# A change to a kernel

A Trainium2 kernel in raw Bass. Each change is traced through the code before it is run; then its result is given, and at the end why.

## The inputs

From the reference program:

~~~python
kernel_name = 'mk_cond_resid_d2_seqx_r4_7a098a'
~~~

The reference program's inputs, by name, type and shape:

~~~text
x: float32 [8, 256, 256]
cond_8: float32 [8, 8]
L0_cond_W_base: float32 [256, 256]
L0_cond_b_base: float32 [256]
L0_cond_As: float32 [8, 16, 256]
L0_cond_Bs: float32 [8, 256, 16]
L1_cond_skill_gate: float32 [8, 256, 1024]
L1_cond_skill_up: float32 [8, 256, 1024]
L1_cond_skill_down: float32 [8, 1024, 256]
L1_cond_shared_gate: float32 [256, 1024]
L1_cond_shared_up: float32 [256, 1024]
L1_cond_shared_down: float32 [1024, 256]
~~~

## The kernel

This version passes the check below. Lines that stand in the diff are not repeated here, as marked.

~~~python
from contextlib import ExitStack
import concourse.bass as bass
from concourse import mybir
def cond_resid_kernel(nc, x, small, base_wT, experts, shared, outT, B, E):
    F32, F32R, BF16, U32 = mybir.dt.float32, mybir.dt.float32r, mybir.dt.bfloat16, mybir.dt.uint32
    ALU, ACT, AX = mybir.AluOpType, mybir.ActivationFunctionType, mybir.AxisListType
    P = 128
    H, T = x.shape[0] // B, x.shape[1]
    KH = H // P
    ITEMS = 2
    PT = ITEMS * T
    IC = KH * T
    PAIRS = B // ITEMS
    CHUNKS = shared.shape[0] // P
    CW = shared.shape[1]
    QUARTERS = experts.shape[0] // (E * P)
    QC = CHUNKS // QUARTERS
    QW = QC * CW
    ROUTED = ITEMS * 2 * QUARTERS
    PER_S = ROUTED // CHUNKS
    STEPS = CHUNKS + ROUTED
# ... lines 22 to 30 stand in the diff
    RAW = 4
# ... lines 32 to 46 stand in the diff
        def sb(name, shape, dt=F32):
            return ctx.enter_context(nc.sbuf_tensor(name, shape, dt))
        def sem(name):
            return ctx.enter_context(nc.semaphore(name))
# ... lines 51 to 70 stand in the diff
        top_e = sb("top_e", [P, B, TOP], U32)
        share, share_mix, route_w = (sb(n, [P, B, 2]) for n in ("share", "share_mix", "route_w"))
        idle = sb("idle", [P, T], BF16)
        s_raw = sb("s_raw", [P, CW])
        s_hi, s_lo = sb("s_hi", [P, CHUNKS, CW], F32R), sb("s_lo", [P, CHUNKS, CW], F32R)
        w_raw = sb("w_raw", [P, RAW, QW])
        w_hi, w_lo = sb("w_hi", [P, SPLIT, QW], F32R), sb("w_lo", [P, SPLIT, QW], F32R)
        gelu = sb("gelu", [P, 2, PT])
        hid = sb("hid", [P, 2, PT])
        sb("hid_offset", [P, 48])
        hid_hi, hid_lo = sb("hid_hi", [P, HB, PT], F32R), sb("hid_lo", [P, HB, PT], F32R)
        y = sb("y", [P, KH, PT])
        def bank(name):
            return ctx.enter_context(nc.psum_tensor(name, [P, PT], F32))
        gate_ps = [bank(f"gate_ps{i}") for i in range(2)]
        up_ps = [bank(f"up_ps{i}") for i in range(2)]
# ... lines 87 to 95 stand in the diff
        routing = sem("routing")
        shifted_exp = sem("shifted_exp")
        top_done = sem("top_done")
        chosen = sem("chosen")
# ... lines 100 to 111 stand in the diff
        hid_done, hid_hi_done, hid_lo_done = sem("hid_done"), sem("hid_hi_done"), sem("hid_lo_done")
        down_done = sem("down_done")
        out_ready = sem("out_ready")
        y_done = sem("y_done")
        y_stored = [sem(f"y_stored{m}") for m in range(KH)]
        last_y_done, last_y_stored = sem("last_y_done"), sem("last_y_stored")
        x_v = x.rearrange("(b k p) t -> p (b k) t", p=P, k=KH)
        outT_v = outT.rearrange("(k p) t -> p k t", p=P)
        def out_of(it, i, m):
# ... lines 121 to 126 stand in the diff
            return tile[:, cols(parity(it) * (ITEMS * IC) + i * IC, IC)]
        def x1_chunk(tile, it, i, k):
            return tile[:, cols(parity(it) * (ITEMS * IC) + i * IC + k * T, T)]
        def x1_pair(tile, it, k):
            v = tile[:].rearrange("p (n t) -> p n t", t=T)
            start = parity(it) * (ITEMS * KH) + k
            if isinstance(start, int):
                return v[:, start:start + (ITEMS - 1) * KH + 1:KH, :]
            return v[:, bass.DynSlice(start, ITEMS, KH), :]
        def cols(start, n):
            return slice(start, start + n) if isinstance(start, int) else bass.ds(start, n)
        block = ctx.enter_context(nc.Block())
        @block.sync
# ... lines 140 to 153 stand in the diff
                    sp.dma_start(outT_v[:, m, cols(it * PT, PT)], y[:, m, :]).then_inc(y_stored[m], 16)
            def load_pair(it, first=False, last=False):
                for r in range(ROUTED):
                    if r == RAW + AHEAD and not first:
                        store_y(it - 1)
                    if r == RAW and not last:
# ... lines 160 to 181 stand in the diff
            load_pair(PAIRS - 1, last=True)
            last = (PAIRS - 1) * PT
            sp.wait_ge(last_y_done, KH)
            sp.dma_start(outT_v[:, :, last:last + T], y[:, :, 0:T]).then_inc(last_y_stored, 16)
            for m in range(KH):
                sp.wait_ge(last_y_done, KH + m + 1)
                sp.dma_start(outT_v[:, m, last + T:last + PT], y[:, m, T:PT]).then_inc(last_y_stored, 16)
            for m in range(KH):
                sp.wait_ge(y_stored[m], 16 * (PAIRS - 1))
            sp.wait_ge(last_y_stored, 16 * (1 + KH))
        @block.gpsimd
# ... lines 193 to 206 stand in the diff
                if earlier(it):
                    act.wait_ge(lora_ready, it * ITEMS)
# ... lines 209 to 217 stand in the diff
                act.wait_ge(w0_done, it * ITEMS + (i + 1))
                if earlier(it):
                    act.wait_ge(l0_ready, it * ITEMS)
                nc.scalar.activation(w0_hi[:, i, :], w0[:, i, :], ACT.Copy).then_inc(w0_hi_done, 1)
# ... lines 222 to 249 stand in the diff
                    if not first or s >= HB:
                        act.wait_ge(down_done, it * STEPS + (s - HB + 1))
                    nc.scalar.activation(hid_hi[:, s % HB, :], hid[:, s % 2, :], ACT.Copy).then_inc(hid_hi_done, 1)
                    if not last:
                        for i in range(ITEMS):
                            if s == X_STEP + i:
                                mixed_b_part(it + 1, i)
                                x_part(it + 1, i)
                            if s == W_STEP + i:
                                w0_part(it + 1, i)
                            if s == X1_STEP + i:
# ... lines 261 to 283 stand in the diff
            pair(PAIRS - 1, last=True)
        @block.vector
        def _(dve):
            route_n = [0]
            def link(ins):
                route_n[0] += 1
                ins.then_inc(routing, 1)
                dve.wait_ge(routing, route_n[0])
            def over_e(t):
                return t[:].broadcast_to([P, B, E])
            def route_shift():
                link(nc.vector.tensor_reduce(top_logit[:], logits, AX.X, ALU.max))
                link(nc.vector.tensor_tensor(shifted[:], logits, over_e(top_logit), ALU.subtract))
            def softmax():
                dve.wait_ge(shifted_exp, 1)
                link(nc.vector.tensor_reduce(total[:], shifted[:], AX.X, ALU.add))
                link(nc.vector.reciprocal(total[:], total[:]))
                link(nc.vector.tensor_tensor(prob[:], shifted[:], over_e(total), ALU.mult))
            def choose(items):
                for b in items:
                    nc.vector.max(top[:, b, :], prob[:, b, :]).then_inc(top_done, 1)
                for b in items:
                    dve.wait_ge(top_done, b + 1)
                    nc.vector.max_index(top_e[:, b, :], top[:, b, :], prob[:, b, :]).then_inc(chosen, 1)
            def weigh():
                link(nc.vector.tensor_tensor(both[:], top[:, :, 0:1], top[:, :, 1:2], ALU.add))
                link(nc.vector.reciprocal(both[:], both[:]))
                link(nc.vector.tensor_tensor(share[:], top[:, :, 0:2], both[:].broadcast_to([P, B, 2]), ALU.mult))
                link(nc.vector.tensor_scalar(share_mix[:], share[:], 1.0 - MIX, None, ALU.mult))
                link(nc.vector.scalar_tensor_tensor(route_w[:], share[:], MIX, share_mix[:], ALU.mult, ALU.add))
            weight_of = route_w[:].rearrange("p b n -> p (b n)")
            def lo_part(out, value, hi):
                return nc.vector.tensor_tensor(out, value, hi.bitcast(F32), ALU.subtract)
            def x_part(it, i):
# ... lines 318 to 333 stand in the diff
            def w0_part(it, i):
                dve.wait_ge(w0_hi_done, it * ITEMS + (i + 1))
                lo_part(w0_lo[:, i, :], w0[:, i, :], w0_hi[:, i, :]).then_inc(w0_lo_done, 1)
            def x1_make(it, i):
                dve.wait_ge(l0_ready, it * ITEMS + (i + 1))
                for m in range(KH):
# ... lines 340 to 352 stand in the diff
            def last_residual(i, m):
                it = PAIRS - 1
                if i < ITEMS - 1:
                    dve.wait_ge(down_done, it * STEPS + LAST_OF_FIRST_ITEM + 1)
                elif m < KH - 1:
                    dve.wait_ge(out_ready, it * (KH - 1) + (m + 1))
                else:
                    dve.wait_ge(down_done, it * STEPS + STEPS)
                if i == 0:
                    dve.wait_ge(y_stored[m], 16 * it)
                nc.vector.tensor_tensor(y[:, m, i * T:(i + 1) * T], out_of(it, i, m), x1_chunk(x1, it, i, m), ALU.add) \
                  .then_inc(last_y_done, 1)
            def residual(it, m):
                if m < KH - 1:
                    dve.wait_ge(out_ready, it * (KH - 1) + (m + 1))
                else:
                    dve.wait_ge(down_done, it * STEPS + STEPS)
                if earlier(it):
                    dve.wait_ge(y_stored[m], 16 * it)
                nc.vector.tensor_tensor(y[:, m, :].rearrange("p (i t) -> p i t", t=T),
# ... lines 373 to 381 stand in the diff
                        ins = nc.vector.tensor_tensor(hid[:, s % 2, :], gelu[:, s % 2, :], up_ps[s % 2][:], ALU.mult)
                    else:
                        w = weight_of[:, cols(it * 4 + n // QUARTERS, 1)]
                        ins = nc.vector.scalar_tensor_tensor(hid[:, s % 2, :], gelu[:, s % 2, :], w, up_ps[s % 2][:],
                                                             ALU.mult, ALU.mult)
                    ins.then_inc(hid_done, 1)
# ... lines 388 to 396 stand in the diff
                        quarter_part(it + 1, n + AHEAD - ROUTED)
                    dve.wait_ge(hid_hi_done, it * STEPS + (s + 1))
                    lo_part(hid_lo[:, s % HB, :], hid[:, s % 2, :], hid_hi[:, s % HB, :]).then_inc(hid_lo_done, 1)
# ... lines 400 to 406 stand in the diff
                                w0_make(it + 1, i)
                                w0_part(it + 1, i)
# ... lines 409 to 440 stand in the diff
            pair(PAIRS - 1, last=True)
            for i in range(ITEMS):
                for m in range(KH):
                    last_residual(i, m)
        @block.tensor
        def _(pe):
            def product(out, w, x, start, stop, items_share_bank=False):
                (wh, wl), (xh, xl) = w, x
                nc.tensor.matmul(out, wl, xh, start=start, stop=False, skip_group_check=items_share_bank)
                nc.tensor.matmul(out, wh, xl, start=False, stop=False, skip_group_check=items_share_bank)
                return nc.tensor.matmul(out, wh, xh, start=False, stop=stop, skip_group_check=items_share_bank)
            def lora(it):
                if earlier(it):
                    pe.wait_ge(x1_done, it * ITEMS)
                for i in range(ITEMS):
                    pe.wait_ge(mixed_b_hi_done, it * ITEMS + (i + 1))
                    pe.wait_ge(mixed_b_lo_done, it * ITEMS + (i + 1))
                    b = slice(i * H, (i + 1) * H)
                    for k in range(KH):
                        a = slice(k * P, (k + 1) * P)
                        ins = product(l0_ps[i][:, k * H:(k + 1) * H], (a_hi[:, a], a_lo[:, a]),
                                      (mixed_b_hi[:, b], mixed_b_lo[:, b]), True, True)
                    ins.then_inc(lora_ready, 1)
# ... lines 464 to 470 stand in the diff
                        for k in range(KH):
                            w = slice(k * H + m * P, k * H + (m + 1) * P)
                            c = slice(i * IC + k * T, i * IC + (k + 1) * T)
                            ins = product(l0_ps[i][:, m * T:(m + 1) * T], (w0_hi[:, i, w], w0_lo[:, i, w]),
# ... lines 475 to 481 stand in the diff
                         lambda k, i=i: (x1_chunk(x1_hi, it, i, k), x1_chunk(x1_lo, it, i, k))) for i in range(ITEMS)]
                i = n // (2 * QUARTERS)
                return w_hi[:, n % SPLIT, :], w_lo[:, n % SPLIT, :], [
# ... lines 485 to 512 stand in the diff
                    for ps, which, ready in ((gate_ps, GATE, gate_ready), (up_ps, UP, up_ready)):
                        for k in range(KH):
                            w = slice(which + k * P, which + (k + 1) * P)
                            ins = product(ps[0][:, i * T:(i + 1) * T], (s_hi[:, 0, w], s_lo[:, 0, w]),
                                          (x1_chunk(x1_hi, 0, i, k), x1_chunk(x1_lo, 0, i, k)), k == 0, k == KH - 1)
# ... lines 518 to 524 stand in the diff
                    hi, lo = s_hi[:, n, :], s_lo[:, n, :]
                    products = [(0, i * T, i) for i in range(ITEMS)]
                else:
                    i = n // (2 * QUARTERS)
                    hi, lo = w_hi[:, n % SPLIT, :], w_lo[:, n % SPLIT, :]
                    products = [(c * CW, c * T, i) for c in range(QC)]
                for m in range(KH):
                    if s == 0 and earlier(it):
                        pe.wait_ge(y_done, it * KH + (m + 1 - KH))
                    for n, (chunk, from_col, i) in enumerate(products):
                        w = slice(chunk + DOWN + m * P, chunk + DOWN + (m + 1) * P)
                        h = slice(from_col, from_col + T)
                        ins = product(out_of(it, i, m), (hi[:, w], lo[:, w]),
                                      (hid_hi[:, s % HB, h], hid_lo[:, s % HB, h]),
                                      s == 0 and (n == 0 or it == PAIRS - 1), False,
                                      items_share_bank=True)
                    if m == KH - 1:
                        ins.then_inc(down_done, 1)
                    elif s == STEPS - 1:
                        ins.then_inc(out_ready, 1)
            def pair(it, first=False, last=False):
                for s in range(STEPS):
                    if first and s == 0:
                        first_gate_up()
                    else:
                        gate_up(it, s, first)
                    if s >= LAG:
                        down(it, s - LAG)
                    elif not first:
                        down(it - 1, s - LAG + STEPS)
                    if not last:
                        if s == LORA_STEP:
                            lora(it + 1)
                        if s == L0_STEP:
                            layer0(it + 1)
            def keep_busy(n):
                for _ in range(n):
                    nc.tensor.matmul(out_ps[0][:, 0:T], idle[:, 0:P], idle[:], start=True, stop=True)
            pe.wait_ge(idle_set, 1)
            keep_busy(WARM)
            pe.wait_ge(a_hi_done, 1)
            pe.wait_ge(a_lo_done, 1)
# ... lines 567 to 572 stand in the diff
            pair(PAIRS - 1, last=True)
            for s in range(STEPS - LAG, STEPS):
                down(PAIRS - 1, s)
def kernel(**inputs):
    import numpy as np
    import concourse.bacc as bacc
    from concourse.bass_utils import run_bass_kernel_spmd
    P = 128
    a = {k: np.asarray(v) for k, v in inputs.items()}
    B, T, H = a["x"].shape
    E, R, C = a["L0_cond_As"].shape
    I = a["L1_cond_shared_gate"].shape[1]
    K, CH, QUARTERS = H // P, I // P, 4
    def chunks(gate, up, down):
        n = gate.shape[0]
        g, u = (w.reshape(n, K, P, CH, P).transpose(0, 3, 2, 1, 4).reshape(n, CH, P, K * P) for w in (gate, up))
        return np.concatenate([g, u, down.reshape(n, CH, P, H)], axis=3)
    w = chunks(a["L1_cond_skill_gate"], a["L1_cond_skill_up"], a["L1_cond_skill_down"])
    QC = CH // QUARTERS
    w = w.reshape(E, QUARTERS, QC, P, 3 * H).transpose(0, 1, 3, 2, 4).reshape(E * QUARTERS * P, QC * 3 * H)
    s = chunks(*(a[f"L1_cond_shared_{n}"][None] for n in ("gate", "up", "down"))).reshape(CH * P, 3 * H)
# ... lines 594 to 603 stand in the diff
        "experts": w,
        "shared": s,
    }
    arrays = {k: np.ascontiguousarray(v) for k, v in arrays.items()}
    nc = bacc.Bacc("TRN2", target_bir_lowering=False, num_devices=1)
    args = [nc.dram_tensor(k, v.shape, mybir.dt.from_np(v.dtype), kind="ExternalInput").ap()
            for k, v in arrays.items()]
    out = nc.dram_tensor("outT", (H, B * T), mybir.dt.float32, kind="ExternalOutput").ap()
    cond_resid_kernel(nc, *args, out, B, E)
    r = run_bass_kernel_spmd(nc, [arrays], core_ids=[0])
    return np.ascontiguousarray(r.results[0]["outT"].T).reshape(B, T, H)
~~~

## The check

Each version is built for the chip and then run in the instruction-level simulator with its race detector on. The run must end, and the outputs must be finite and agree with the reference within bounds. A version can fail by a data race, a semaphore race, a deadlock, NaN or inf, wrong values, a read of memory that it has not written, or a refusal by the build. The simulator fills memory that was never written with NaN and refuses most reads of bytes that still belong to an earlier tile. The race detector takes semaphore waits and drains, with what follows from them, as order. Queue order serves between TensorE's matmuls and transposes, except in the row-tile case below; on another engine it does not order a compute instruction's write after an earlier compute instruction's read, whatever the distance. It also counts as data races, when nothing orders them, two engines on one PSUM bank and 32-partition quadrant, reads included; two matmuls from different row tiles of one tiling mode into one bank and quadrant; and two Pool instructions in which different Q7 cores both read or both write the same 16 partitions, the cores being counted from each operand's start partition. A wait on an engine's compute instruction covers its earlier compute instructions. Most reads of SBUF or PSUM bytes last written under another tensor's name are refused, padding included.

## Change 1, to the kernel above

~~~diff
--- before.py
+++ after.py
@@ -22,9 +22,9 @@
     LORA_SCALE = 32.0 / 16.0
     MIX = 1.0 / 12.0
     GATE, UP, DOWN = 0, H, 2 * H
-    BIAS_AT, MIX_AT, LOGITS_AT = 0, KH, KH + B
-    A_AT = LOGITS_AT + B * E
-    B_AT = A_AT + H
+    MIX_AT, A_AT, BIAS_AT = 0, B, B + H
+    LOGITS_AT = BIAS_AT + KH
+    B_AT = LOGITS_AT + B * E
     assert small.shape == (P, B_AT + H) and PT == 512 and QC * T == PT and CW == 3 * H
     LAG = 2
     HB = 3
@@ -32,15 +32,21 @@
     SPLIT = 4
     AHEAD = 2
     TOP = 8
-    WARM, WARM_BETWEEN = 18, 28
+    WARM, WARM_BETWEEN, WARM_LAYER0 = 16, 10, 16
     X_STEP, LORA_STEP, W_STEP, L0_STEP, X1_STEP = 3, 6, 8, 11, 13
-    def step_of(r):
-        return (PER_S + 1) * (r // PER_S) + 1 + r % PER_S
+    def kinds_of(it):
+        return FIRST_KINDS if isinstance(it, int) and it == 0 else KINDS
+    def step_of(it, r):
+        return kinds_of(it).index((False, r))
     def earlier(it):
         return not isinstance(it, int) or it >= 1
     KINDS = []
     for j in range(CHUNKS):
         KINDS += [(True, j)] + [(False, j * PER_S + i) for i in range(PER_S)]
+    FIRST_KINDS = [(True, 0), (True, 1)]
+    for j in range(CHUNKS):
+        FIRST_KINDS += [(False, j * PER_S + i) for i in range(PER_S)] + [(True, j + 2)] * (j + 2 < CHUNKS)
+    assert len(KINDS) == len(FIRST_KINDS) == STEPS
     LAST_OF_FIRST_ITEM = max(s for s, (is_shared, n) in enumerate(KINDS) if is_shared or n < 2 * QUARTERS)
     ctx = ExitStack()
     with ctx:
@@ -51,20 +57,19 @@
         x_in = sb("x_in", [P, ITEMS * IC])
         x_hi, x_lo = sb("x_hi", [P, ITEMS * IC], F32R), sb("x_lo", [P, ITEMS * IC], F32R)
         small_in = sb("small_in", [P, B_AT + H])
-        bias, mix = small_in[:, BIAS_AT:MIX_AT], sb("mix", [P, B])
-        a_raw, b_raw = small_in[:, A_AT:B_AT], small_in[:, B_AT:B_AT + H]
+        bias, mix = small_in[:, BIAS_AT:LOGITS_AT], sb("mix", [P, B])
+        a_raw, b_raw = small_in[:, A_AT:BIAS_AT], small_in[:, B_AT:B_AT + H]
         sb("a_offset", [P, 16])
         a_hi, a_lo = sb("a_hi", [P, H], F32R), sb("a_lo", [P, H], F32R)
         sb("mixed_b_offset", [P, 48])
         mixed_b_hi, mixed_b_lo = sb("mixed_b_hi", [P, 2 * H], F32R), sb("mixed_b_lo", [P, 2 * H], F32R)
         base = sb("base", [P, KH * H])
         w0 = sb("w0", [P, 2, KH * H])
-        mixed_b = w0[:, 0, :]
         w0_hi, w0_lo = sb("w0_hi", [P, 2, KH * H], F32R), sb("w0_lo", [P, 2, KH * H], F32R)
         x1 = sb("x1", [P, 2 * ITEMS * IC])
         x1_hi, x1_lo = sb("x1_hi", [P, 2 * ITEMS * IC], F32R), sb("x1_lo", [P, 2 * ITEMS * IC], F32R)
         table = sb("table", [P, 4])
-        logits = small_in[:, LOGITS_AT:A_AT].rearrange("p (b e) -> p b e", e=E)
+        logits = small_in[:, LOGITS_AT:B_AT].rearrange("p (b e) -> p b e", e=E)
         shifted, prob = sb("shifted", [P, B, E]), sb("prob", [P, B, E])
         top_logit, total, both = (sb(n, [P, B, 1]) for n in ("top_logit", "total", "both"))
         top = sb("top", [P, B, TOP])
@@ -87,9 +92,12 @@
         out_ps = [bank(f"out_ps{m}") for m in range(KH)]
         l0_ps = [bank(f"l0_ps{i}") for i in range(ITEMS)]
         small_loaded = sem("small_loaded")
+        a_loaded = sem("a_loaded")
         base_loaded = sem("base_loaded")
+        first_x_loaded = [sem(f"first_x_loaded{i}") for i in range(ITEMS)]
         x_loaded = sem("x_loaded")
         s_loaded = sem("s_loaded")
+        first_half_w_loaded = sem("first_half_w_loaded")
         w_loaded = [sem(f"w_loaded{i}") for i in range(RAW)]
         idle_set = sem("idle_set")
         table_set = sem("table_set")
@@ -100,12 +108,15 @@
         mix_scaled = sem("mix_scaled")
         a_hi_done, a_lo_done = sem("a_hi_done"), sem("a_lo_done")
         x_hi_done, x_lo_done = sem("x_hi_done"), sem("x_lo_done")
-        mixed_b_done = sem("mixed_b_done")
+        first_x_lo_done = sem("first_x_lo_done")
         mixed_b_hi_done, mixed_b_lo_done = sem("mixed_b_hi_done"), sem("mixed_b_lo_done")
         lora_ready = sem("lora_ready")
         w0_done, w0_hi_done, w0_lo_done = sem("w0_done"), sem("w0_hi_done"), sem("w0_lo_done")
         l0_ready = sem("l0_ready")
+        first_half_x1_done = sem("first_half_x1_done")
         x1_done, x1_hi_done, x1_lo_done = sem("x1_done"), sem("x1_hi_done"), sem("x1_lo_done")
+        first_s_lo_done = sem("first_s_lo_done")
+        first_half_w_hi_done, first_half_w_lo_done = sem("first_half_w_hi_done"), sem("first_half_w_lo_done")
         s_hi_done, s_lo_done = sem("s_hi_done"), sem("s_lo_done")
         w_hi_done, w_lo_done = sem("w_hi_done"), sem("w_lo_done")
         gate_ready, up_ready, gelu_done = sem("gate_ready"), sem("up_ready"), sem("gelu_done")
@@ -121,6 +132,8 @@
             if isinstance(it, int) and it == PAIRS - 1 and i == ITEMS - 1:
                 return l0_ps[m][:, 0:T]
             return out_ps[m][:, i * T:(i + 1) * T]
+        def s_raw_of(j):
+            return w_raw[:, RAW - 1, 0:CW] if j == 1 else s_raw[:]
         def parity(it):
             return it % 2 if isinstance(it, int) else it & 1
         def x1_item(tile, it, i):
@@ -140,14 +153,18 @@
         def _(sp):
             numbers = top_e[:].rearrange("p b n -> p (b n)")
             def load_x(it):
-                if earlier(it):
-                    sp.wait_ge(x1_done, it * ITEMS)
+                sp.wait_ge(x1_done, it * ITEMS)
                 sp.dma_start(x_in[:].rearrange("p (n t) -> p n t", t=T),
                              x_v[:, cols(it * (ITEMS * KH), ITEMS * KH), :]).then_inc(x_loaded, 16)
+            def load_first_x(i):
+                sp.dma_start(x_in[:, i * IC:(i + 1) * IC].rearrange("p (k t) -> p k t", t=T),
+                             x_v[:, i * KH:(i + 1) * KH, :]).then_inc(first_x_loaded[i], 16)
             def load_shared(j):
-                if j >= 1:
-                    sp.wait_ge(s_lo_done, j)
-                sp.dma_start(s_raw[:], shared[j * P:(j + 1) * P, :]).then_inc(s_loaded, 16)
+                if j == 2:
+                    sp.wait_ge(first_s_lo_done, 1)
+                elif j >= 3:
+                    sp.wait_ge(s_lo_done, j - 1)
+                sp.dma_start(s_raw_of(j), shared[j * P:(j + 1) * P, :]).then_inc(s_loaded, 16)
             def store_y(it):
                 for m in range(KH):
                     sp.wait_ge(y_done, it * KH + (m + 1))
@@ -160,22 +177,34 @@
                         load_x(it + 1)
                     item, choice = r // (2 * QUARTERS), r // QUARTERS % 2
                     if r % QUARTERS == 0:
-                        if first:
-                            sp.wait_ge(chosen, ITEMS if r == 0 else B)
+                        if first and r == 0:
+                            sp.wait_ge(chosen, 1)
+                        elif first and item > 0:
+                            sp.wait_ge(chosen, B)
                         e = sp.value_load(numbers[0:1, cols(it * (ITEMS * TOP) + item * TOP + choice, 1)],
                                           min_val=0, max_val=E - 1)
                         row = sp.snap(e * (QUARTERS * P))
                     if not first or r >= RAW:
                         sp.wait_ge(w_lo_done, it * ROUTED + (r - RAW + 1))
-                    sp.dma_start(w_raw[:, r % RAW, :], experts[bass.ds(row + (r % QUARTERS) * P, P), :]) \
-                      .then_inc(w_loaded[r % RAW], 16)
-                    if first and r % PER_S == PER_S - 1 and 1 + r // PER_S < CHUNKS:
-                        load_shared(1 + r // PER_S)
-            sp.dma_start(small_in[:], small).then_inc(small_loaded, 16)
-            load_x(0)
+                    elif r == RAW - 1:
+                        sp.wait_ge(s_lo_done, 1)
+                    if first and r == 0:
+                        sp.dma_start(w_raw[:, 0, 0:CW], experts[bass.ds(row, P), 0:CW]) \
+                          .then_inc(first_half_w_loaded, 16)
+                        sp.dma_start(w_raw[:, 0, CW:QW], experts[bass.ds(row, P), CW:QW]).then_inc(w_loaded[0], 16)
+                    else:
+                        sp.dma_start(w_raw[:, r % RAW, :], experts[bass.ds(row + (r % QUARTERS) * P, P), :]) \
+                          .then_inc(w_loaded[r % RAW], 16)
+                    if first and r % PER_S == PER_S - 1 and 2 + r // PER_S < CHUNKS:
+                        load_shared(2 + r // PER_S)
+            sp.dma_start(small_in[:, 0:BIAS_AT], small[:, 0:BIAS_AT]).then_inc(a_loaded, 16)
+            sp.dma_start(small_in[:, BIAS_AT:], small[:, BIAS_AT:]).then_inc(small_loaded, 16)
             sp.dma_start(base[:].rearrange("p (k n) -> p k n", k=KH), base_wT.rearrange("(k p) n -> p k n", p=P)) \
               .then_inc(base_loaded, 16)
+            for i in range(ITEMS):
+                load_first_x(i)
             load_shared(0)
+            load_shared(1)
             load_pair(0, first=True)
             with sp.Fori(1, PAIRS - 1) as it:
                 load_pair(it)
@@ -193,14 +222,13 @@
         def _(pool):
             nc.gpsimd.memset(table[:], 0.0).then_inc(table_set, 1)
             nc.gpsimd.memset(idle[:], 0.0).then_inc(idle_set, 1)
-            for i in range(ITEMS):
-                pool.wait_ge(x_hi_done, i + 1)
-                c = slice(i * IC, (i + 1) * IC)
-                nc.gpsimd.tensor_tensor(x_lo[:, c], x_in[:, c], x_hi[:, c].bitcast(F32), ALU.subtract) \
-                  .then_inc(x_lo_done, 1)
+            pool.wait_ge(x_hi_done, 1)
+            nc.gpsimd.tensor_tensor(x_lo[:, 0:IC], x_in[:, 0:IC], x_hi[:, 0:IC].bitcast(F32), ALU.subtract) \
+              .then_inc(first_x_lo_done, 1)
             pool.wait_ge(s_hi_done, 1)
+            pool.wait_ge(routing, 5)
             nc.gpsimd.tensor_tensor(s_lo[:, 0, :], s_raw[:], s_hi[:, 0, :].bitcast(F32), ALU.subtract) \
-              .then_inc(s_lo_done, 1)
+              .then_inc(first_s_lo_done, 1)
         @block.scalar
         def _(act):
             def mixed_b_part(it, i):
@@ -209,9 +237,11 @@
                 nc.scalar.activation(mixed_b_hi[:, i * H:(i + 1) * H], b_raw, ACT.Copy,
                                      scale=mix[:, cols(it * ITEMS + i, 1)]).then_inc(mixed_b_hi_done, 1)
             def x_part(it, i):
-                act.wait_ge(x_loaded, 16 * (it + 1))
                 if earlier(it):
+                    act.wait_ge(x_loaded, 16 * it)
                     act.wait_ge(l0_ready, it * ITEMS)
+                else:
+                    act.wait_ge(first_x_loaded[i], 16)
                 nc.scalar.activation(x_hi[:, i * IC:(i + 1) * IC], x_in[:, i * IC:(i + 1) * IC], ACT.Copy) \
                   .then_inc(x_hi_done, 1)
             def w0_part(it, i):
@@ -222,28 +252,45 @@
             def x1_part(it, i):
                 act.wait_ge(x1_done, it * ITEMS + (i + 1))
                 nc.scalar.activation(x1_item(x1_hi, it, i), x1_item(x1, it, i), ACT.Copy).then_inc(x1_hi_done, 1)
+            def first_x1_part(i):
+                for k in range(KH):
+                    act.wait_ge(x1_done if k == KH - 1 else first_half_x1_done, i + 1)
+                    ins = nc.scalar.activation(x1_chunk(x1_hi, 0, i, k), x1_chunk(x1, 0, i, k), ACT.Copy)
+                ins.then_inc(x1_hi_done, 1)
             def shared_part(j):
                 act.wait_ge(s_loaded, 16 * (j + 1))
-                nc.scalar.activation(s_hi[:, j, :], s_raw[:], ACT.Copy).then_inc(s_hi_done, 1)
+                nc.scalar.activation(s_hi[:, j, :], s_raw_of(j), ACT.Copy).then_inc(s_hi_done, 1)
+            def first_quarter_part():
+                act.wait_ge(first_half_w_loaded, 16)
+                nc.scalar.activation(w_hi[:, 0, 0:CW], w_raw[:, 0, 0:CW], ACT.Copy).then_inc(first_half_w_hi_done, 1)
+                act.wait_ge(w_loaded[0], 16)
+                nc.scalar.activation(w_hi[:, 0, CW:QW], w_raw[:, 0, CW:QW], ACT.Copy).then_inc(w_hi_done, 1)
             def quarter_part(it, r, known_free=False):
                 act.wait_ge(w_loaded[r % RAW], it * (16 * ROUTED // RAW) + 16 * (r // RAW + 1))
                 if r >= SPLIT:
-                    act.wait_ge(down_done, it * STEPS + (step_of(r - SPLIT) + 1))
+                    act.wait_ge(down_done, it * STEPS + (step_of(it, r - SPLIT) + 1))
                 elif not known_free:
-                    act.wait_ge(down_done, it * STEPS + (step_of(r - SPLIT + ROUTED) + 1 - STEPS))
+                    act.wait_ge(down_done, it * STEPS + (step_of(it - 1, r - SPLIT + ROUTED) + 1 - STEPS))
                 nc.scalar.activation(w_hi[:, r % SPLIT, :], w_raw[:, r % RAW, :], ACT.Copy).then_inc(w_hi_done, 1)
             def pair(it, first=False, last=False):
-                for s, (is_shared, n) in enumerate(KINDS):
+                for s, (is_shared, n) in enumerate(kinds_of(it)):
                     act.wait_ge(gate_ready, it * STEPS + (s + 1))
                     if not first or s >= 2:
                         act.wait_ge(hid_done, it * STEPS + (s - 1))
                     nc.scalar.activation(gelu[:, s % 2, :], gate_ps[s % 2][:], ACT.Gelu_apprx_tanh) \
                       .then_inc(gelu_done, 1)
-                    if is_shared:
-                        if first and n + 1 < CHUNKS:
-                            shared_part(n + 1)
+                    if first and s == 0:
+                        first_quarter_part()
+                    elif first and s + AHEAD < STEPS:
+                        next_shared, next_n = FIRST_KINDS[s + AHEAD]
+                        if next_shared:
+                            shared_part(next_n)
+                        else:
+                            quarter_part(it, next_n, known_free=True)
+                    elif is_shared:
+                        pass
                     elif n + AHEAD < ROUTED:
-                        quarter_part(it, n + AHEAD, known_free=first)
+                        quarter_part(it, n + AHEAD)
                     elif not last:
                         quarter_part(it + 1, n + AHEAD - ROUTED)
                     act.wait_ge(hid_done, it * STEPS + (s + 1))
@@ -261,23 +308,23 @@
                                 x1_part(it + 1, i)
             act.wait_ge(table_set, 1)
             nc.scalar.activation(table[:, 0:1], table[:, 1:2], ACT.Exp)
-            act.wait_ge(small_loaded, 16)
+            act.wait_ge(a_loaded, 16)
             nc.scalar.activation(a_hi[:], a_raw, ACT.Copy).then_inc(a_hi_done, 1)
             act.wait_ge(mix_scaled, 1)
+            act.wait_ge(small_loaded, 16)
             for i in range(ITEMS):
                 mixed_b_part(0, i)
             x_part(0, 0)
             act.wait_ge(routing, 2)
             nc.scalar.activation(shifted[:], shifted[:], ACT.Exp).then_inc(shifted_exp, 1)
+            for i in range(ITEMS):
+                w0_part(0, i)
             x_part(0, 1)
-            for i in range(ITEMS):
-                w0_part(0, i)
             shared_part(0)
             nc.scalar.activation(table[:, 2:3], table[:, 3:4], ACT.Gelu_apprx_tanh)
-            x1_part(0, 0)
-            quarter_part(0, 0, known_free=True)
-            x1_part(0, 1)
-            quarter_part(0, 1, known_free=True)
+            for i in range(ITEMS):
+                first_x1_part(i)
+            shared_part(1)
             pair(0, first=True)
             with act.Fori(1, PAIRS - 1) as it:
                 pair(it)
@@ -318,16 +365,12 @@
                 dve.wait_ge(x_hi_done, it * ITEMS + (i + 1))
                 c = slice(i * IC, (i + 1) * IC)
                 lo_part(x_lo[:, c], x_in[:, c], x_hi[:, c]).then_inc(x_lo_done, 1)
-            def mixed_b_make(it, i):
-                if earlier(it):
-                    dve.wait_ge(w0_hi_done, it * ITEMS)
-                nc.vector.tensor_scalar(mixed_b[:, i * H:(i + 1) * H], b_raw, mix[:, cols(it * ITEMS + i, 1)], None,
-                                        ALU.mult).then_inc(mixed_b_done, 1)
             def mixed_b_part(it, i):
-                dve.wait_ge(mixed_b_done, it * ITEMS + (i + 1))
                 dve.wait_ge(mixed_b_hi_done, it * ITEMS + (i + 1))
                 c = slice(i * H, (i + 1) * H)
-                lo_part(mixed_b_lo[:, c], mixed_b[:, c], mixed_b_hi[:, c]).then_inc(mixed_b_lo_done, 1)
+                nc.vector.scalar_tensor_tensor(mixed_b_lo[:, c], b_raw, mix[:, cols(it * ITEMS + i, 1)],
+                                               mixed_b_hi[:, c].bitcast(F32), ALU.mult, ALU.subtract) \
+                  .then_inc(mixed_b_lo_done, 1)
             def w0_make(it, i):
                 dve.wait_ge(lora_ready, it * ITEMS + (i + 1))
                 nc.vector.tensor_tensor(w0[:, i, :], l0_ps[i][:], base[:], ALU.add).then_inc(w0_done, 1)
@@ -340,13 +383,21 @@
                     ins = nc.vector.scalar_tensor_tensor(
                         x1_chunk(x1, it, i, m), l0_ps[i][:, m * T:(m + 1) * T], bias[:, m:m + 1],
                         x_in[:, i * IC + m * T:i * IC + (m + 1) * T], ALU.add, ALU.add)
-                ins.then_inc(x1_done, 1)
+                    if m == KH - 1:
+                        ins.then_inc(x1_done, 1)
+                    elif not earlier(it):
+                        ins.then_inc(first_half_x1_done, 1)
             def x1_part(it, i):
                 dve.wait_ge(x1_hi_done, it * ITEMS + (i + 1))
                 lo_part(x1_item(x1_lo, it, i), x1_item(x1, it, i), x1_item(x1_hi, it, i)).then_inc(x1_lo_done, 1)
             def shared_part(j):
                 dve.wait_ge(s_hi_done, j + 1)
-                lo_part(s_lo[:, j, :], s_raw[:], s_hi[:, j, :]).then_inc(s_lo_done, 1)
+                lo_part(s_lo[:, j, :], s_raw_of(j), s_hi[:, j, :]).then_inc(s_lo_done, 1)
+            def first_quarter_part():
+                dve.wait_ge(first_half_w_hi_done, 1)
+                lo_part(w_lo[:, 0, 0:CW], w_raw[:, 0, 0:CW], w_hi[:, 0, 0:CW]).then_inc(first_half_w_lo_done, 1)
+                dve.wait_ge(w_hi_done, 1)
+                lo_part(w_lo[:, 0, CW:QW], w_raw[:, 0, CW:QW], w_hi[:, 0, CW:QW]).then_inc(w_lo_done, 1)
             def quarter_part(it, r):
                 dve.wait_ge(w_hi_done, it * ROUTED + (r + 1))
                 lo_part(w_lo[:, r % SPLIT, :], w_raw[:, r % RAW, :], w_hi[:, r % SPLIT, :]).then_inc(w_lo_done, 1)
@@ -373,9 +424,11 @@
                                         out_ps[m][:].rearrange("p (i t) -> p i t", t=T), x1_pair(x1, it, m),
                                         ALU.add).then_inc(y_done, 1)
             def pair(it, first=False, last=False):
-                for s, (is_shared, n) in enumerate(KINDS):
+                for s, (is_shared, n) in enumerate(kinds_of(it)):
                     dve.wait_ge(gelu_done, it * STEPS + (s + 1))
                     dve.wait_ge(up_ready, it * STEPS + (s + 1))
+                    if first and s == 2:
+                        weigh()
                     if not first or s >= 2:
                         dve.wait_ge(hid_lo_done, it * STEPS + (s - 1))
                     if is_shared:
@@ -388,9 +441,16 @@
                     if s == LAG - 1 and not first:
                         for m in range(KH):
                             residual(it - 1, m)
-                    if is_shared:
-                        if first and n + 1 < CHUNKS:
-                            shared_part(n + 1)
+                    if first and s == 0:
+                        first_quarter_part()
+                    elif first and s + AHEAD < STEPS:
+                        next_shared, next_n = FIRST_KINDS[s + AHEAD]
+                        if next_shared:
+                            shared_part(next_n)
+                        else:
+                            quarter_part(it, next_n)
+                    elif is_shared:
+                        pass
                     elif n + AHEAD < ROUTED:
                         quarter_part(it, n + AHEAD)
                     elif not last:
@@ -400,7 +460,6 @@
                     if not last:
                         for i in range(ITEMS):
                             if s == X_STEP + i:
-                                mixed_b_make(it + 1, i)
                                 mixed_b_part(it + 1, i)
                                 x_part(it + 1, i)
                             if s == W_STEP + i:
@@ -409,32 +468,30 @@
                             if s == X1_STEP + i:
                                 x1_make(it + 1, i)
                                 x1_part(it + 1, i)
-            dve.wait_ge(small_loaded, 16)
-            nc.vector.tensor_scalar(mix[:], small_in[:, MIX_AT:LOGITS_AT], LORA_SCALE, None, ALU.mult) \
+            dve.wait_ge(a_loaded, 16)
+            nc.vector.tensor_scalar(mix[:], small_in[:, MIX_AT:A_AT], LORA_SCALE, None, ALU.mult) \
               .then_inc(mix_scaled, 1)
-            dve.wait_ge(mix_scaled, 1)
-            for i in range(ITEMS):
-                mixed_b_make(0, i)
             dve.wait_ge(a_hi_done, 1)
             lo_part(a_lo[:], a_raw, a_hi[:]).then_inc(a_lo_done, 1)
-            mixed_b_part(0, 0)
+            dve.wait_ge(mix_scaled, 1)
+            for i in range(ITEMS):
+                mixed_b_part(0, i)
+            dve.wait_ge(small_loaded, 16)
             route_shift()
-            mixed_b_part(0, 1)
+            dve.wait_ge(base_loaded, 16)
+            for i in range(ITEMS):
+                w0_make(0, i)
+            for i in range(ITEMS):
+                w0_part(0, i)
+            x_part(0, 1)
             softmax()
-            choose(range(ITEMS))
-            dve.wait_ge(base_loaded, 16)
-            w0_make(0, 0)
-            w0_make(0, 1)
-            w0_part(0, 0)
-            w0_part(0, 1)
-            choose(range(ITEMS, B))
+            choose([0])
             for i in range(ITEMS):
                 x1_make(0, i)
             for i in range(ITEMS):
                 x1_part(0, i)
-            quarter_part(0, 0)
-            weigh()
-            quarter_part(0, 1)
+            shared_part(1)
+            choose(range(1, B))
             pair(0, first=True)
             with dve.Fori(1, PAIRS - 1) as it:
                 pair(it)
@@ -464,7 +521,10 @@
             def layer0(it):
                 for i in range(ITEMS):
                     pe.wait_ge(x_hi_done, it * ITEMS + (i + 1))
-                    pe.wait_ge(x_lo_done, it * ITEMS + (i + 1))
+                    if it == 0 and i == 0:
+                        pe.wait_ge(first_x_lo_done, 1)
+                    else:
+                        pe.wait_ge(x_lo_done, it * ITEMS + i)
                     pe.wait_ge(w0_hi_done, it * ITEMS + (i + 1))
                     pe.wait_ge(w0_lo_done, it * ITEMS + (i + 1))
                     for m in range(KH):
@@ -475,7 +535,7 @@
                                           (x_hi[:, c], x_lo[:, c]), k == 0, k == KH - 1)
                     ins.then_inc(l0_ready, 1)
             def step_products(it, s):
-                is_shared, n = KINDS[s]
+                is_shared, n = kinds_of(it)[s]
                 if is_shared:
                     return s_hi[:, n, :], s_lo[:, n, :], [
                         (0, slice(i * T, (i + 1) * T),
@@ -485,28 +545,35 @@
                     (c * CW, slice(c * T, (c + 1) * T),
                      lambda k: (x1_chunk(x1_hi, it, i, k), x1_chunk(x1_lo, it, i, k))) for c in range(QC)]
             def gate_up(it, s, first):
-                is_shared, n = KINDS[s]
+                is_shared, n = kinds_of(it)[s]
                 if s == 0:
                     pe.wait_ge(x1_hi_done, it * ITEMS + ITEMS)
                     pe.wait_ge(x1_lo_done, it * ITEMS + ITEMS)
-                if not is_shared:
+                in_halves = first and not is_shared and n == 0
+                if in_halves:
+                    pe.wait_ge(first_half_w_hi_done, 1)
+                    pe.wait_ge(first_half_w_lo_done, 1)
+                elif not is_shared:
                     pe.wait_ge(w_hi_done, it * ROUTED + (n + 1))
                     pe.wait_ge(w_lo_done, it * ROUTED + (n + 1))
                 elif first:
                     pe.wait_ge(s_hi_done, n + 1)
-                    pe.wait_ge(s_lo_done, n + 1)
+                    pe.wait_ge(s_lo_done, n)
                 hi, lo, groups = step_products(it, s)
                 for ps, which, ready, free in ((gate_ps, GATE, gate_ready, gelu_done), (up_ps, UP, up_ready, hid_done)):
                     if not first or s >= 2:
                         pe.wait_ge(free, it * STEPS + (s - 1))
                     for at, out, x in groups:
+                        if in_halves and which == GATE and at > 0:
+                            pe.wait_ge(w_hi_done, 1)
+                            pe.wait_ge(w_lo_done, 1)
                         for k in range(KH):
                             w = slice(at + which + k * P, at + which + (k + 1) * P)
                             ins = product(ps[s % 2][:, out], (hi[:, w], lo[:, w]), x(k), k == 0, k == KH - 1)
                     ins.then_inc(ready, 1)
             def first_gate_up():
                 pe.wait_ge(s_hi_done, 1)
-                pe.wait_ge(s_lo_done, 1)
+                pe.wait_ge(first_s_lo_done, 1)
                 for i in range(ITEMS):
                     pe.wait_ge(x1_hi_done, i + 1)
                     pe.wait_ge(x1_lo_done, i + 1)
@@ -518,7 +585,7 @@
                         if i == ITEMS - 1:
                             ins.then_inc(ready, 1)
             def down(it, s):
-                is_shared, n = KINDS[s]
+                is_shared, n = kinds_of(it)[s]
                 pe.wait_ge(hid_hi_done, it * STEPS + (s + 1))
                 pe.wait_ge(hid_lo_done, it * STEPS + (s + 1))
                 if is_shared:
@@ -567,6 +634,7 @@
             lora(0)
             keep_busy(WARM_BETWEEN)
             layer0(0)
+            keep_busy(WARM_LAYER0)
             pair(0, first=True)
             for it in range(1, PAIRS - 1):
                 pair(it)
@@ -594,10 +662,10 @@
     arrays = {
         "x": a["x"].transpose(0, 2, 1).reshape(B * H, T),
         "small": np.concatenate([
+            np.repeat(a["cond_8"].T, R, axis=0),
+            a["L0_cond_As"].reshape(E * R, C),
             a["L0_cond_b_base"].reshape(K, P).T,
-            np.repeat(a["cond_8"].T, R, axis=0),
             np.tile(a["cond_8"].reshape(1, B * E), (P, 1)),
-            a["L0_cond_As"].reshape(E * R, C),
             a["L0_cond_Bs"].transpose(0, 2, 1).reshape(E * R, H),
         ], axis=1),
         "base_wT": a["L0_cond_W_base"].T,
~~~

### Trace

1. Hunks in order.
 - Constants: `small` columns become mix, A, bias, logits, B. `FIRST_KINDS`, `kinds_of` and `step_of(it, r)` appear.
 - SBUF: slices of `small_in` move; the alias `mixed_b` of `w0` goes.
 - Semaphores: `a_loaded`, `first_x_loaded[i]`, `first_half_w_loaded`, `first_x_lo_done`, `first_half_x1_done`, `first_s_lo_done` and two half-w ones are added; `mixed_b_done` goes.
 - `s_raw_of(1)` is `w_raw[:, 3, 0:CW]`.
 - SP: split loads of small, x and quarter 0; shared 0 and 1 are loaded up front; `chosen` waits change.
 - Pool: `x_lo` item 0 only, and `s_lo[0]` after `routing` 5.
 - ACT, DVE: new prologue, halves of quarter 0, `weigh()` at s == 2.
 - PE: new wait counts, `keep_busy(WARM_LAYER0)` on `out_ps[0]`.
 - Host: columns of `small` reordered.

2. Shapes. PT = 512 and ITEMS = 2 give T = 256. `QC * T == PT` gives QC = 2. The host's QUARTERS = 4 gives CHUNKS = 8, ROUTED = 16, PER_S = 2, STEPS = 24. The l0 bank of 512 columns holds KH*H, so H = 256, KH = 2, CW = 768, QW = 1536.

3. Does the small layout agree on both sides? Device: mix B, A H, bias KH, logits B*E, B_raw H. Host: repeat (B), As, b_base, tile, Bs. They match. The first DMA covers `0:BIAS_AT`, which is mix and A; ACT's `a_hi` and DVE's `mix` wait `a_loaded` 16. ACT waits `small_loaded` before `b_raw`, DVE before logits. This closes.

4. Is `mixed_b_lo` ordered? DVE waits `mixed_b_hi_done`, then computes `b_raw * mix - hi`, two SBUF tensors and a [P,1] scalar. For pair 0 it waited `mix_scaled` too. For later pairs ACT waits `lora_ready, it * ITEMS` before overwriting hi, and DVE waits on that ACT instruction, so PE's old reads of lo are ordered before the write. Dropping the `w0_hi_done` wait is harmless because `w0` is no longer written here.

5. Counts of `x_lo_done`. DVE's `x_part(0, 1)` gives 1, `x_part(1, 0)` 2, `x_part(1, 1)` 3. PE waits `it * ITEMS + i`: (0,1) 1, (1,0) 2, (1,1) 3. Item (0,0) uses `first_x_lo_done`. `x_loaded` starts at `load_x(1)`, and ACT waits `16 * it`. `first_x_loaded[i]` has one DMA each. These close.

6. Prologue deadlock? PE `lora` needs the mixed_b parts; DVE then does `route_shift` (routing 2), `w0_make`, `w0_part`, `x_part(0,1)`, `softmax` (routing 5). ACT runs x item 0, exp after routing 2, w0, x item 1, shared 0. PE `layer0` needs those only. DVE `x1_make` follows `l0_ready`; ACT's `first_x1_part` follows `first_half_x1_done` and `x1_done`. Pool's wait for routing 5 needs nothing from its own `s_lo`. No cycle.

7. FIRST_KINDS is S0 S1 R0 R1 S2 R2 R3 S3 R4 R5 S4 ... S7 R12 R13 R14 R15, 24 in all. At s=0 R0 is prepared in halves, at s=1 R1, at s=2 S2, at s=6 R4, waiting `down_done` 2+1 = 3, which PE gives in its s=4. At s=22 and 23, n+AHEAD is 16 and 17, so `quarter_part(1, 0)` and `(1, 1)` run.

8. Does `step_of(it - 1, ...)` err for a register `it` of 1? R12 and R13 stand at 19 and 20 in KINDS, 20 and 21 in FIRST_KINDS, but their reuse as r=0,1 of pair 1 is traced with integer it = 1, so FIRST_KINDS serves: wait 21. In the loop at it = 1 only r=2,3 of that pair are traced, needing R14 and R15, at 22 and 23 in both lists. That closes it.

9. Slot 3 of `w_raw`. Shared 1 lands there; ACT reads it, DVE's `shared_part(1)` increments `s_lo_done` to 1 after `s_hi_done` 2. SP waits `s_lo_done, 1` at r == 3 before overwriting. Slot 0 reuse at r=4 waits `w_lo_done` 1, after both halves. `s_raw`: load 2 waits `first_s_lo_done`, load 3 `s_lo_done` 2. Data accesses are ordered provided the load waits mean what they say.

10. Do they? The load semaphore: `load_shared(0)` and `load_shared(1)` stand in adjacent lines. With j = 0 neither branch of `if j == 2 ... elif j >= 3` waits, and with j = 1 neither does. Both end in `.then_inc(s_loaded, 16)`. So two DMAs are in flight on one semaphore. ACT's `shared_part(0)` waits `s_loaded, 16`, then reads `s_raw`. Before the change `load_shared(1)` waited `s_lo_done` 1, which followed the consumption of load 0.

11. Might queue order save it? The Trainium skill's DMA page says completion is not FIFO per issuing engine, and that with two DMAs in flight on one semaphore the later one's partial increments can fill the earlier one's count. Nothing between the two issues waits for load 0. The wait for 16 can therefore be met by increments of load 1 while part of `s_raw` is missing.

12. The same at 32: `load_shared(2)` waits only `first_s_lo_done` 1, which follows load 0, not load 1. Loads 1 and 2 can both be in flight when ACT waits `s_loaded, 32`. Other load streams keep one DMA in flight per semaphore: `first_x_loaded[i]`, `first_half_w_loaded` against `w_loaded[0]`, `a_loaded` against `small_loaded`. `last_y_stored` has several but is waited only at its total.

13. Remaining places. `chosen` 1 is the first `max_index`, and item 1 waits B. `weigh()` precedes the first routed product at s=2. The `top` reads follow DVE's `top_done` waits. PE's `s_lo_done, n` gives 1 for S1, 2 for S2. In halves, the GATE product at column CW waits `w_hi_done` and `w_lo_done` 1, and UP comes after. `keep_busy` on `out_ps[0]` is PE alone, before `down` starts with start set.

14. Weighing. Values, banks and progress hold along the intended schedule. The fault is `s_loaded`: unordered increments can meet the wait for 16, and later the wait for 32. The structure is present on every schedule, and it is met early, in the prologue. The forecast is a semaphore race; the remaining doubt is whether the detector takes two DMAs of one SP queue as ordered.

Verdict before the run: it fails with a semaphore race (chance of passing: 17 in 100).

### Result

The version failed with a semaphore race.

~~~text
SemaphoreRace: Activation (I-700) waits for semaphore $106 s_loaded >= 16, which can be met by SP (I-57) (incremented it to 16) and also by SP (I-58) (incremented it to 32): on hardware the wait may pass after either.
~~~

## Trying a fix

Steps 10 to 12 found this. SP's I-57 and I-58 are likely `load_shared(0)` and `load_shared(1)`; ACT's I-700 is its wait for 16. Overlapping loads need different semaphores where a wait is for less than their total. Alternating two by parity mends the wait for 32 too and leaves the early loads in place.

~~~diff
--- before.py
+++ after.py
@@ -97,5 +97,5 @@
         first_x_loaded = [sem(f"first_x_loaded{i}") for i in range(ITEMS)]
         x_loaded = sem("x_loaded")
-        s_loaded = sem("s_loaded")
+        s_loaded = [sem(f"s_loaded{i}") for i in range(2)]
         first_half_w_loaded = sem("first_half_w_loaded")
         w_loaded = [sem(f"w_loaded{i}") for i in range(RAW)]
@@ -165,5 +165,5 @@
                 elif j >= 3:
                     sp.wait_ge(s_lo_done, j - 1)
-                sp.dma_start(s_raw_of(j), shared[j * P:(j + 1) * P, :]).then_inc(s_loaded, 16)
+                sp.dma_start(s_raw_of(j), shared[j * P:(j + 1) * P, :]).then_inc(s_loaded[j % 2], 16)
             def store_y(it):
                 for m in range(KH):
@@ -259,5 +259,5 @@
                 ins.then_inc(x1_hi_done, 1)
             def shared_part(j):
-                act.wait_ge(s_loaded, 16 * (j + 1))
+                act.wait_ge(s_loaded[j % 2], 16 * (j // 2 + 1))
                 nc.scalar.activation(s_hi[:, j, :], s_raw_of(j), ACT.Copy).then_inc(s_hi_done, 1)
             def first_quarter_part():
~~~

Load 2 follows Pool's use of load 0, and load 3 waits `s_lo_done` 2, after load 1 is consumed; later loads wait likewise. Each semaphore then has one load in flight, and the waits become 16, 16, 32, 32 and so on. One semaphore is added, with no new wait, and each changed wait's count is reached by the loads up to its own, so no deadlock can come from the patch. A second fault hidden behind the first remains the main risk; the counts of `w_lo_done`, `x_lo_done` and `down_done` close by hand. Chance of passing: 88 in 100.

The patched version passed the check.

The run confirms that alternating `s_loaded` by parity removes the race and that the early loads do not deadlock; the patched version was not run on a chip. The patch cures the fault. It adds no wait and gives up no overlap of the change: loads 0 and 1, and 1 and 2, may still be in flight together. The printed code shows no other load stream to mend.

## Why change 1 failed

The rule comes from the DMA page of the Trainium skill: a wait for less than the total of two DMAs in flight on one semaphore can be met by increments of either, so it does not show that the earlier one has landed.

Before the change, `load_shared(1)` first waited for `s_lo_done` 1, which followed the consumption of load 0.

The fault is real on a chip: the skill records partitions read stale on trn2 in such a case.

The trace in hindsight. The forecast was right. Step 10 decided it, from the two unguarded calls on `s_loaded`, and step 11 gave the chip rule.

Step 6 is false in "PE `layer0` needs those only": its item 0 also waits for `first_x_lo_done` 1 from Pool. No cycle results, since Pool needs only `x_hi_done` 1 there.

Step 8 is false in "only r=2,3 of that pair are traced": the loop body traces r = 2 to 15 of it, and of these only r = 2 and 3 look back to the previous pair. Its "wait 21" holds for r = 0 alone; for r = 1 the wait is 22. The order it claims stands.

The result settles the doubt in step 14: one SP queue does not count as order between these two loads' increments of `s_loaded`. Step 12's second case, the wait for 32, was not named by the message; the patched version does not have it, since loads 1 and 2 increment different semaphores.

To carry over. When a change gives a second load its own buffer and drops the wait before it, check whether both DMAs still increment one semaphore and whether any wait is for less than their total.
